# A change to a kernel

A Trainium2 kernel in raw Bass. Each change is traced through the code before it is run; then its result is given, and at the end why.

## The inputs

From the reference program:

~~~python
kernel_name = 'mk_prb_d1_jaxref_r2_6b548a'
_drawn_inputs = setup_inputs
def setup_inputs(seed: int=0):
    np.random.seed(seed)
    _w = jnp.asarray
    def _L0_attn_setup():
        import jax, jax.numpy as jnp
        import numpy as np
        N, B, C = (144, 64, 512)
        H = 16
        P_PER_TASK = 4
        NUM_TASKS = 7
        def _prompt_mask(n, p, num_tasks, dtype):
            P = (num_tasks + 1) * p
            r = jnp.arange(n)[:, None]
            c = jnp.arange(n)[None, :]
            blocked = (c < P) & ~((r < P) & (r >= c // p * p))
            return jnp.where(blocked, -jnp.inf, 0.0).astype(dtype)
        key = jax.random.key(seed)
        k1, k2, k3 = jax.random.split(key, 3)
        x = jax.random.normal(k1, (N, B, C), dtype=jnp.float32)
        Wqkv = jax.random.normal(k2, (3 * C, C), dtype=jnp.float32) * 0.02
        bqkv = jnp.zeros((3 * C,), dtype=jnp.float32)
        Wproj = jax.random.normal(k3, (C, C), dtype=jnp.float32) * 0.02
        bproj = jnp.zeros((C,), dtype=jnp.float32)
        return {'x': x, 'Wqkv': Wqkv, 'bqkv': bqkv, 'Wproj': Wproj, 'bproj': bproj}
    _L0_attn_in = _L0_attn_setup()
    def _L0_ffn_setup():
        import jax, jax.numpy as jnp
        import numpy as np
        FP8_MAX = 448.0
        SCALE = 1.0
        _FP8_DTYPE = getattr(jnp, 'float8_e4m3fn', jnp.float16)
        def quantize_e4m3(t, scale):
            return jnp.clip(t / scale, -FP8_MAX, FP8_MAX).astype(_FP8_DTYPE)
        key = jax.random.key(seed)
        kx, kw = jax.random.split(key)
        B, N, C, F = (8, 2048, 512, 512)
        x = jax.random.normal(kx, (B, N, C), dtype=jnp.float32)
        weight = jax.random.normal(kw, (F, C), dtype=jnp.float32) * 0.02
        bias = jnp.zeros((F,), dtype=jnp.float32)
        return {'x': x, 'weight': weight, 'bias': bias}
    _L0_ffn_in = _L0_ffn_setup()
    _d = {'L0_attn_x': _L0_attn_in['x'], 'L0_attn_Wqkv': _L0_attn_in['Wqkv'], 'L0_attn_bqkv': _L0_attn_in['bqkv'], 'L0_attn_Wproj': _L0_attn_in['Wproj'], 'L0_attn_bproj': _L0_attn_in['bproj'], 'L0_ffn_weight': _L0_ffn_in['weight'], 'L0_ffn_bias': _L0_ffn_in['bias']}
    _x0 = _d['L0_attn_x']
    _d['L0_attn_x'] = jax.random.normal(jax.random.fold_in(jax.random.key(seed), 1), (8, 2048, 512), dtype=_x0.dtype)
    del _x0
    return _d
def setup_inputs(seed=0):
    import zlib
    import numpy as np
    out = dict(_drawn_inputs(seed))
    spreads = {'L0_attn_bqkv': (0.0, 0.1), 'L0_attn_bproj': (0.0, 0.1), 'L0_ffn_bias': (0.0, 0.1)}
    factors = {}
    for name, (base, spread) in spreads.items():
        noise = np.random.default_rng([zlib.crc32(name.encode()), seed]).standard_normal(out[name].shape)
        drawn = base * np.exp(spread * noise) if base else spread * noise
        out[name] = jnp.asarray(drawn.astype(out[name].dtype))
    for name, factor in factors.items():
        out[name] = (out[name] * factor).astype(out[name].dtype)
    return out
~~~

## The kernel

This version passes the check below. Parts that the changes do not touch are left out, as marked.

~~~python
from contextlib import ExitStack
import concourse.bass as bass
from concourse import mybir
F32 = mybir.dt.float32
F16 = mybir.dt.float16
BF16 = mybir.dt.bfloat16
FP8 = mybir.dt.float8e4
I32 = mybir.dt.int32
ALU = mybir.AluOpType
ACT = mybir.ActivationFunctionType
AX_X = mybir.AxisListType.X
AX_XY = mybir.AxisListType.XY
P = 128
N = 8
B = 2048
C = 512
H = 16
D = C // H
KC = C // P
QKV = 3 * C
# ... lines 21 to 23 left out
PAIR = 2 * N
QUAD = 4 * C
UNITS = 12
FP8_MAX = 448.0
CHIP_FP8_MAX = 240.0
L_STATS, L_CENTRE, L_NORM, L_KV, L_Q, L_FIRST, L_QK, L_SHIFT, L_SOFT, L_PV, L_SUM, L_RES, L_SPLIT, L_LIN, L_PROJ = \
    1, 2, 3, 4, 5, 7, 8, 9, 10, 11, 12, 12, 13, 14, 15
XT, OT, PRODS = 4, 2, 4
# ... lines 32 to 51 left out
def live(i, j, lag):
    return not isinstance(i, int) or 0 <= i * PAIR + j - lag < TILES
def at(i, j, first_slot):
    return isinstance(i, int) and (i, j) == (0, first_slot)
# ... lines 56 to 63 left out
def attention_and_fp8_linear(nc, x, Wqkv, bqkv, Wproj, bproj, Wffn, bffn, out):
    x_v = x.rearrange("n (i two b) c -> n i two b c", two=2, b=P)
    out_v = out.rearrange("n (i two b) c -> n i two b c", two=2, b=P)
    with ExitStack() as ctx:
        def sb(name, shape, dt):
            return ctx.enter_context(nc.sbuf_tensor(name, shape, dt))
# ... lines 70 to 73 left out
        wqkv_hi = sb("wqkv_hi", [P, KC, QKV], F16)
        wqkv_lo = sb("wqkv_lo", [P, KC, QKV], F16)
        wproj_hi = sb("wproj_hi", [P, KC, C], F16)
        wproj_lo = sb("wproj_lo", [P, KC, C], F16)
        wffn_q = sb("wffn_q", [P, KC, C], BF16)
        out_bias_rows = sb("out_bias_rows", [P, C], BF16)
        q_bias = sb("q_bias", [P, C], F32)
        k_bias = sb("k_bias", [P, C], F32)
        v_bias_col = sb("v_bias_col", [P, KC], F32)
# ... lines 83 to 92 stand in the diff
        minus_half = sb("minus_half", [P, 1], F32)
        xn = sb("xn", [P, 4, C], F32)
# ... lines 95 to 101 left out
        x8 = sb("x8", [P, 2, C], FP8)
        xT = sb("xT", [P, XT, 2 * KC, P], F16)
        xT8 = sb("xT8", [P, PAIR, KC // 2, P], F16)
        kv = sb("kv", [P, 2 * 2 * N * C], F32)
# ... lines 106 to 108 left out
        prod_qk = sb("prod_qk", [P, 5, C], F32)
        q_first = sb("q_first", [P, C], F32)
        scores = sb("scores", [P, 2, H, N], F32)
        row_max = sb("row_max", [P, 2, H], F32)
        shifted = sb("shifted", [P, 2, H, N], F32)
        exps = sb("exps", [P, 4, H, N], F32)
        row_sum = sb("row_sum", [P, H], F32)
        inv_sum = sb("inv_sum", [P, 4, H], F32)
        probs = sb("probs", [P, 2, H, N], F32)
        prod_pv = sb("prod_pv", [P, PRODS, QUAD], F32)
        o_nat = sb("o_nat", [P, 2, C], F32)
        o16 = sb("o16", [P, 2, 2 * C], F16)
        oT = sb("oT", [P, OT, 2 * KC, P], F16)
# ... lines 122 to 139 stand in the diff
        wproj_loaded = sem("wproj_loaded")
        wffn_loaded = sem("wffn_loaded")
        bqkv_loaded = sem("bqkv_loaded")
        bq_loaded = sem("bq_loaded")
        bk_loaded = sem("bk_loaded")
        v_bias_loaded = sem("v_bias_loaded")
        out_biases_loaded = sem("out_biases_loaded")
        consts_set = sem("consts_set")
        ident_ready = sem("ident_ready")
        amax_steps = sem("amax_steps")
        amax_parts = sem("amax_parts")
        amax_ready = sem("amax_ready")
        scale_steps = sem("scale_steps")
        scales_ready = sem("scales_ready")
        bias_steps = sem("bias_steps")
        bias_rows_ready = sem("bias_rows_ready")
        k_bias_ready = sem("k_bias_ready")
        q_bias_ready = sem("q_bias_ready")
        banks_opened = sem("banks_opened")
        o_split_seen, oT_free_seen, x_hi_q_seen, xT8_free_seen, x_lo_seen, xT_free_seen = (
            sem(n) for n in ("o_split_seen", "oT_free_seen", "x_hi_q_seen", "xT8_free_seen", "x_lo_seen", "xT_free_seen"))
        out_biases_scaled = sem("out_biases_scaled")
        out_bias_summed = sem("out_bias_summed")
        v_bias_split = sem("v_bias_split")
        v_bias_projected = sem("v_bias_projected")
        wffn_clipped = sem("wffn_clipped")
        wffn_halved = sem("wffn_halved")
        q_half_ready = sem("q_half_ready")
        small_ready = sem("small_ready")
        diagonals_ready = sem("diagonals_ready")
        wffn_transposed = sem("wffn_transposed")
        wffn_ready = sem("wffn_ready")
        w_transposed = sem("w_transposed")
        w_hi_ready = sem("w_hi_ready")
        w_ready = sem("w_ready")
        x_loaded = [sem(f"x_loaded{k}") for k in range(4)]
# ... lines 176 to 189 left out
        k_preset, q_preset, proj_preset = (sem(n) for n in ("k_preset", "q_preset", "proj_preset"))
# ... lines 191 to 206 left out
        o_lo_ready = sem("o_lo_ready")
        proj_summed = sem("proj_summed")
# ... lines 209 to 244 stand in the diff
                    sp.dma_start(xs[:, n % 4, :],
                                 x_v[n % N, i + n // PAIR, (n // N) % 2]).then_inc(res_loaded[n % 4], 16)
                if at(i, j, L_SPLIT):
                    sp.wait_ge(v_bias_projected, 1)
                if live(i, j, L_SPLIT):
                    n = j - L_SPLIT
                    after(sp, o_lo_ready, tile_count(i, n))
                    sp.sem_inc(o_split_seen, 1)
                    after(sp, proj_summed, tile_count(i, n - OT))
                    sp.sem_inc(oT_free_seen, 1)
                    sp.dma_start_transpose(oT[:, n % OT, :, :], o16[:, n % 2, :]).then_inc(oT_moved[n % OT], 16)
                if live(i, j, L_NORM):
                    n = j - L_NORM
                    after(sp, x_hi_q_ready, tile_count(i, n))
                    sp.sem_inc(x_hi_q_seen, 1)
# ... lines 260 to 273 left out
            run_slots(sp, slot)
            for k in range(4):
                sp.wait_ge(y_stored[k], 16 * (TILES // 4))
        @block.gpsimd
        def _(pool):
            nc.gpsimd.memset(ident[:, :], 0.0).then_inc(consts_set, 1)
            pool.wait_ge(consts_set, 1)
            nc.gpsimd.affine_select(out=ident[:, :], in_=ident[:, :], compare_op=ALU.not_equal, fill=1.0,
                                    base=0, pattern=[[-1, P]], channel_multiplier=1).then_inc(ident_ready, 1)
# ... lines 283 to 291 stand in the diff
                pool.wait_ge(bias_steps, 2)
                nc.gpsimd.tensor_tensor(bias_rest, b, hi, ALU.subtract).then_inc(bias_steps, 1)
                pool.wait_ge(bias_steps, 3)
                nc.gpsimd.tensor_copy(mid, bias_rest).then_inc(bias_steps, 1)
                pool.wait_ge(bias_steps, 4)
                nc.gpsimd.tensor_tensor(bias_rest, bias_rest, mid, ALU.subtract).then_inc(bias_steps, 1)
# ... lines 298 to 317 stand in the diff
                o = prod_pv[:, u % PRODS, :].rearrange("p (h d m) -> p h d m", d=D, m=4)
                after(pool, probs_ready, tile_count(i, n))
                after(pool, v_kept, tile_count(i, N * (n // N) + m0 + 3))
# ... lines 321 to 329 stand in the diff
                    after(pool, inv_ready, tile_count(i, n))
                    after(pool, pv_multiplied, unit_count(i, last_unit(n - 2)))
                    nc.gpsimd.tensor_tensor(probs[:, n % 2, :, 0:keys], exps[:, n % 4, :, 0:keys],
                                            inv_sum[:, n % 4, :].unsqueeze(2).broadcast_to([P, H, keys]),
                                            ALU.mult).then_inc(probs_ready, 1)
                    products(i, n, *key_units(n)[0])
                if live(i, j, L_SHIFT):
# ... lines 337 to 340 left out
                    nc.gpsimd.tensor_tensor(shifted[:, n % 2, :, 0:keys], scores[:, n % 2, :, 0:keys],
                                            row_max[:, n % 2, :].unsqueeze(2).broadcast_to([P, H, keys]),
                                            ALU.subtract).then_inc(shifted_ready, 1)
# ... lines 344 to 363 left out
                if live(i, j, L_FIRST) and keys_of(j - L_FIRST) == N:
                    n = j - L_FIRST
                    after(pool, q_copied, heavy_count(i, n))
                    after(pool, k_kept, tile_count(i, N * (n // N)))
                    after(pool, qk_reduced, unit_count(i, units_before(n - 1)))
                    nc.gpsimd.tensor_tensor(prod_qk[:, 0, :], q_first[:, :], k_all[:, (n // N) % 2, 0, :],
                                            ALU.mult).then_inc(first_key_multiplied, 1)
                if live(i, j, L_PROJ):
# ... lines 372 to 374 left out
                    nc.gpsimd.tensor_tensor(xs[:, n % 4, :], xs[:, n % 4, :], projected[:, :],
                                            ALU.add).then_inc(y_ready, 1)
# ... lines 377 to 410 stand in the diff
                    after(act, shifted_ready, tile_count(i, n))
                    after(act, probs_ready, tile_count(i, n - 4))
                    nc.scalar.activation(exps[:, n % 4, :, 0:keys], shifted[:, n % 2, :, 0:keys], ACT.Exp,
                                         scale=exp_scale[:, 0:1]).then_inc(exps_ready, 1)
                if live(i, j, L_FIRST) and keys_of(j - L_FIRST) == N:
# ... lines 416 to 418 left out
                    nc.scalar.activation(q_first[:, :], q_ps[n % 4][:, :], ACT.Copy).then_inc(q_copied, 1)
                if live(i, j, L_Q):
                    preset_q(i, j - L_Q)
                if live(i, j, L_CENTRE):
# ... lines 423 to 428 left out
                    nc.scalar.activation(minus_mean[:, :], mean_var[:, r, 0:1], ACT.Copy,
                                         scale=-1.0).then_inc(minus_mean_ready, 1)
# ... lines 431 to 436 left out
                if live(i, j, L_NORM):
# ... lines 438 to 440 left out
                    nc.scalar.activation(xn[:, n % 4, :], xn[:, n % 4, :], ACT.Copy,
                                         scale=rstd[:, n % 2, :]).then_inc(xn_ready, 1)
# ... lines 443 to 447 left out
                if live(i, j, L_NORM):
# ... lines 449 to 453 left out
                    nc.scalar.activation(x8[:, n % 2, :], xn[:, n % 4, :], ACT.Copy,
                                         saturate=False).then_inc(x_hi_q_ready, 1)
                if live(i, j, L_PROJ):
# ... lines 457 to 459 left out
                    nc.scalar.activation(projected[:, :], proj_ps[:, :], ACT.Copy,
                                         scale=out_scale[:, 0:1]).then_inc(proj_scaled, 1)
                if live(i, j, L_LIN):
                    n = j - L_LIN
                    after(act, lin_summed, tile_count(i, n))
                    after(act, proj_preset, tile_count(i, n - 1))
                    nc.scalar.activation(linear16[:, :], lin_ps[:, :], ACT.Copy).then_inc(lin_rounded, 1)
                    if at(i, j, L_LIN):
                        act.wait_ge(out_bias_summed, 1)
                    after(act, lin_rounded, tile_count(i, n))
# ... lines 470 to 475 stand in the diff
                    after(act, k_summed, tile_count(i, n))
                    after(act, qk_multiplied, unit_count(i, UNITS * (g - 1) - 1))
# ... lines 478 to 484 stand in the diff
                    after(act, v_summed, tile_count(i, n))
                    after(act, pv_multiplied, unit_count(i, UNITS * (g - 1) - 1))
                    nc.scalar.activation(v_all[:, g % 2, :, n % N], v_ps[:, :], ACT.Copy).then_inc(v_kept, 1)
# ... lines 488 to 517 stand in the diff
                    last = nc.tensor.matmul(acc[:, :], t[:, tc, :], w[:, c, col:col + 512],
                                            start=first and k == 0, stop=k == len(parts) - 1,
                                            skip_group_check=not first)
                return last
            def wait_for_lin(i, j):
                if live(i, j, L_LIN):
                    n = j - L_LIN
                    after(pe, xT8_moved[n % 2], 16 * ring_count(i, n, 2))
# ... lines 526 to 537 stand in the diff
                if live(i, j, L_PROJ):
                    n = j - L_PROJ
# ... lines 540 to 542 left out
                    nc.tensor.matmul(proj_ps[:, :], ones[:, :], out_bias_rows[:, :], start=False, stop=False,
                                     skip_group_check=True)
                    split_products(proj_ps, oT[:, n % OT, :, :], wproj_hi, wproj_lo, 0, first=False).then_inc(proj_summed, 1)
                if live(i, j, L_LIN) and not live(i, j, L_PROJ):
                    wait_for_lin(i, j)
                if live(i, j, L_LIN):
                    n = j - L_LIN
                    x8_pairs = xT8[:, n % PAIR, :, :].bitcast(FP8).rearrange("p j (t e) -> p j t e", e=2)
                    for c in range(KC):
                        last = nc.tensor.matmul(lin_ps[:, :], x8_pairs[:, c // 2, :, c % 2], wffn_q[:, c, :],
                                                start=c == 0, stop=c == KC - 1)
                    last.then_inc(lin_summed, 1)
                if live(i, j, L_KV):
                    n = j - L_KV
                    t = xT[:, n % XT, :, :]
# ... lines 558 to 563 stand in the diff
                    n = j - L_Q
                    after(pe, q_preset, tile_count(i, n))
                    split_products(q_ps[n % 4], xT[:, n % XT, :, :], wqkv_hi, wqkv_lo, 0,
                                   first=False).then_inc(q_summed, 1)
# ... lines 568 to 617 stand in the diff
                after(dve, qk_reduced, unit_count(i, u - 1))
                shared = keys_of(n) == N and m0 == 0
                row, m1 = (0, m0 + 1) if shared else (1, m0)
                k = k_all[:, (n // N) % 2, m1:m0 + 4, :]
                qb = q_ps[n % 4][:, :].unsqueeze(1).broadcast_to([P, m0 + 4 - m1, C])
                nc.vector.tensor_tensor(prod_qk[:, 1:1 + m0 + 4 - m1, :], qb, k, ALU.mult).then_inc(qk_multiplied, 1)
# ... lines 624 to 626 left out
                after(dve, shifted_ready, tile_count(i, n - 2))
                nc.vector.tensor_reduce(scores[:, n % 2, :, m0:m0 + 4].rearrange("p h m -> p m h"),
# ... lines 629 to 646 stand in the diff
                if live(i, j, L_STATS):
                    n = j - L_STATS
                    after(dve, x_loaded[n % 4], 16 * ring_count(i, n, 4))
                    after(dve, mean_var_ready, tile_count(i, n - 1))
                    nc.vector.bn_stats(stats[:, :], xn[:, n % 4, :]).then_inc(stats_ready, 1)
                    after(dve, minus_mean_ready, tile_count(i, n - 2))
                    after(dve, stats_ready, tile_count(i, n))
                if live(i, j, L_SUM):
                    n = j - L_SUM
                    units = len(key_units(n))
                    place = units_before(n) % PRODS
# ... lines 658 to 702 left out
~~~

## The check

Each version is built for the chip and then run in the instruction-level simulator with its race detector on. The run must end, and the outputs must be finite and agree with the reference within bounds. A version can fail by a data race, a semaphore race, a deadlock, NaN or inf, wrong values, a read of memory that it has not written, or a refusal by the build. The simulator fills memory that was never written with NaN and refuses most reads of bytes that still belong to an earlier tile.

## Change 1, to the kernel above

~~~diff
--- before.py
+++ after.py
@@ -83,10 +83,11 @@
         bqkv_nat = sb("bqkv_nat", [P, QKV // P], F32)
         ones = sb("ones", [P, P], BF16)
         ident = sb("ident", [P, P], F32)
-        amax = sb("amax", [P, 8], F32)
-        scale = sb("scale", [P, 2], F32)
-        unscale = sb("unscale", [P, 2], F32)
-        exponent = sb("exponent", [P, 2], I32)
+        amax = sb("amax", [P, 5], F32)
+        amax_part = sb("amax_part", [P, 4], F32)
+        scale = sb("scale", [P, 4], F32)
+        unscale = sb("unscale", [P, 4], F32)
+        exponent = sb("exponent", [P, 4], I32)
         exp_scale = sb("exp_scale", [P, 1], F32)
         out_scale = sb("out_scale", [P, 1], F32)
         out_unscale = sb("out_unscale", [P, 1], F32)
@@ -122,18 +123,17 @@
         projected = sb("projected", [P, C], F32)
         k_ps, v_ps, lin_ps, proj_ps = (bank(n) for n in ("k_ps", "v_ps", "lin_ps", "proj_ps"))
         q_ps = tuple(bank(f"q_ps{k}") for k in range(4))
-        wqkv_nat = kv[:, 0:6144].rearrange("p (j c) -> p j c", c=C)
-        wproj_nat = kv[:, 6144:8192].rearrange("p (j c) -> p j c", c=C)
-        wffn_nat = kv[:, 8192:10240]
-        clipped = kv[:, 10240:12288]
-        half_w = kv[:, 12288:14336]
-        q_small = kv[:, 14336:14848].bitcast(FP8)
-        q_half_small = kv[:, 14848:15360].bitcast(FP8)
-        q_half = kv[:, 15360:15872].bitcast(FP8)
-        diagonals = kv[:, 15872:16064].bitcast(BF16).rearrange("p (a n) -> p a n", n=P)
-        bo_all, bffn_all = (prod_pv[:, 0, k * C:(k + 1) * C] for k in range(2))
-        bias_rest = prod_pv[:, 1, 0:C]
-        bias_parts = [prod_pv[:, 1, C + k * (C // 2):C + (k + 1) * (C // 2)].bitcast(BF16) for k in range(3)]
+        wqk_nat = kv[:, 4096:8192].rearrange("p (j c) -> p j c", c=C)
+        wv_nat = kv[:, 12288:14336].rearrange("p (j c) -> p j c", c=C)
+        wproj_nat = kv[:, 14336:16384].rearrange("p (j c) -> p j c", c=C)
+        wffn_nat, clipped = (prod_pv[:, k, :] for k in range(2))
+        half_w = prod_qk[:, 0:4, :].rearrange("p m c -> p (m c)")
+        bo_all, bffn_all = (prod_pv[:, 2, k * C:(k + 1) * C] for k in range(2))
+        q_small, q_half_small = (prod_pv[:, 2, (2 + k) * C:(3 + k) * C].bitcast(FP8) for k in range(2))
+        bias_rest = prod_pv[:, 3, 0:C]
+        bias_parts = [prod_pv[:, 3, C + k * (C // 2):C + (k + 1) * (C // 2)].bitcast(BF16) for k in range(3)]
+        q_half = prod_pv[:, 3, 1280:1792].bitcast(FP8)
+        diagonals = prod_pv[:, 3, 1792:1984].bitcast(BF16).rearrange("p (a n) -> p a n", n=P)
         wk_loaded = sem("wk_loaded")
         wv_loaded = sem("wv_loaded")
         wq_loaded = sem("wq_loaded")
@@ -209,36 +209,47 @@
         proj_scaled = sem("proj_scaled")
         y_ready = sem("y_ready")
         banks = (lin_ps, proj_ps, k_ps, v_ps, *q_ps)
-        N_PARTS = 4 * KC
-        def part_bank(w):
-            return banks[(KC + w) % len(banks)]
+        KEYS, VALUES, QUERIES, PROJ = range(4)
+        w_loaded = (wk_loaded, wv_loaded, wq_loaded, wproj_loaded)
+        PART_BANKS = (lin_ps, proj_ps, k_ps, v_ps, *q_ps, lin_ps, proj_ps, q_ps[2], q_ps[3], lin_ps, proj_ps, lin_ps, proj_ps)
+        PART_AFTER = {8: 0, 9: 1, 10: 6, 11: 7, 12: 8, 13: 9, 14: 12, 15: 13}
+        def natural(what, o):
+            return (wqk_nat[:, o, :], wv_nat[:, o, :], wqk_nat[:, KC + o, :], wproj_nat[:, o, :])[what]
+        def whole(what):
+            return (kv[:, 4096:6144], kv[:, 12288:14336], kv[:, 6144:8192], kv[:, 14336:16384])[what]
         def part_place(w):
             what, c = w // KC, w % KC
-            if what == 3:
-                return wproj_hi, wproj_lo, c, 0, 1
-            return wqkv_hi, wqkv_lo, c, (C, 2 * C, 0)[what], 0
+            if what == PROJ:
+                return wproj_hi, wproj_lo, c, 0, what
+            return wqkv_hi, wqkv_lo, c, (C, 2 * C, 0)[what], what
         block = ctx.enter_context(nc.Block())
         @block.sync
         def _(sp):
-            sp.dma_start(wffn_nat.rearrange("p (j c) -> p j c", c=C),
-                         Wffn.rearrange("(j p) c -> p j c", p=P)).then_inc(wffn_loaded, 16)
             Wqkv_v = Wqkv.rearrange("(j p) c -> p j c", p=P)
-            sp.dma_start(wqkv_nat[:, KC:2 * KC], Wqkv_v[:, KC:2 * KC]).then_inc(wk_loaded, 16)
-            sp.dma_start(wqkv_nat[:, 2 * KC:3 * KC], Wqkv_v[:, 2 * KC:3 * KC]).then_inc(wv_loaded, 16)
-            sp.dma_start(wqkv_nat[:, 0:KC], Wqkv_v[:, 0:KC]).then_inc(wq_loaded, 16)
+            def load_x(i, n):
+                sp.dma_start(xn[:, n % 4, :], x_v[n % N, i, n // N]).then_inc(x_loaded[n % 4], 16)
+            load_x(0, 0)
+            load_x(0, 1)
+            sp.dma_start(wqk_nat[:, 0:KC], Wqkv_v[:, KC:2 * KC]).then_inc(wk_loaded, 16)
+            sp.dma_start(bqkv_nat[:, :], bqkv.rearrange("(p j) -> p j", p=P)).then_inc(bqkv_loaded, 16)
+            load_x(0, 2)
+            sp.dma_start(wv_nat, Wqkv_v[:, 2 * KC:3 * KC]).then_inc(wv_loaded, 16)
+            sp.dma_start(k_bias[:, :], bqkv[C:2 * C].partition_broadcast(P)).then_inc(bk_loaded, 16)
+            sp.dma_start(wqk_nat[:, KC:2 * KC], Wqkv_v[:, 0:KC]).then_inc(wq_loaded, 16)
+            sp.dma_start(q_bias[:, :], bqkv[0:C].partition_broadcast(P)).then_inc(bq_loaded, 16)
+            load_x(0, 3)
             sp.dma_start(wproj_nat, Wproj.rearrange("(j p) c -> p j c", p=P)).then_inc(wproj_loaded, 16)
-            sp.dma_start(bqkv_nat[:, :], bqkv.rearrange("(p j) -> p j", p=P)).then_inc(bqkv_loaded, 16)
-            sp.dma_start(k_bias[:, :], bqkv[C:2 * C].partition_broadcast(P)).then_inc(bk_loaded, 16)
-            sp.dma_start(q_bias[:, :], bqkv[0:C].partition_broadcast(P)).then_inc(bq_loaded, 16)
             with nc.allow_non_contiguous_dma(reason="512 numbers, once"):
                 sp.dma_start(v_bias_col[:, :], bqkv[2 * C:3 * C].rearrange("(k p) -> p k", p=P)).then_inc(v_bias_loaded, 16)
             sp.dma_start(bo_all, bproj.partition_broadcast(P)).then_inc(out_biases_loaded, 16)
             sp.dma_start(bffn_all, bffn.partition_broadcast(P)).then_inc(out_biases_loaded, 16)
+            sp.dma_start(wffn_nat.rearrange("p (j c) -> p j c", c=C),
+                         Wffn.rearrange("(j p) c -> p j c", p=P)).then_inc(wffn_loaded, 16)
             def slot(i, j):
-                if live(i, j, 0):
+                if live(i, j, 0) and i * PAIR + j >= 4:
                     n = j
                     after(sp, x_lo_ready, tile_count(i, n - 4))
-                    sp.dma_start(xn[:, n % 4, :], x_v[n % N, i, n // N]).then_inc(x_loaded[n % 4], 16)
+                    load_x(i, n)
                 if live(i, j, L_RES):
                     n = j - L_RES
                     after(sp, y_stored[n % 4], 16 * (ring_count(i, n, 4) - 1))
@@ -283,9 +294,11 @@
             nc.gpsimd.memset(ones[:, :], 1.0).then_inc(consts_set, 1)
             nc.gpsimd.memset(minus_half[:, :], -0.5).then_inc(consts_set, 1)
             nc.gpsimd.memset(out_bias_rows[:, :], 0.0).then_inc(consts_set, 1)
-            pool.wait_ge(amax_parts, 1)
-            nc.gpsimd.partition_all_reduce(amax[:, 6:8], amax[:, 4:6], P,
-                                           bass.bass_isa.ReduceOp.max).then_inc(amax_ready, 1)
+            pool.wait_ge(consts_set, 4)
+            def largest(what):
+                pool.wait_ge(amax_parts, what + 1)
+                nc.gpsimd.partition_all_reduce(amax[:, what:what + 1], amax_part[:, what:what + 1], P,
+                                               bass.bass_isa.ReduceOp.max).then_inc(amax_ready, 1)
             def split_into_rows(b, rows):
                 hi, mid, low = bias_parts
                 nc.gpsimd.tensor_copy(hi, b).then_inc(bias_steps, 1)
@@ -298,20 +311,20 @@
                 pool.wait_ge(bias_steps, 5)
                 nc.gpsimd.tensor_copy(low, bias_rest).then_inc(bias_steps, 1)
                 pool.wait_ge(bias_steps, 6)
-                pool.wait_ge(consts_set, 4)
                 for k, part in enumerate((hi, mid, low)):
                     nc.gpsimd.tensor_copy(rows[32 * k:32 * k + 1, :], part[32 * k:32 * k + 1, :]).then_inc(bias_rows_ready, 1)
                     pool.wait_ge(bias_rows_ready, k + 1)
-            pool.wait_ge(scales_ready, 1)
-            pool.wait_ge(bk_loaded, 16)
-            nc.gpsimd.tensor_scalar(k_bias[:, :], k_bias[:, :], scale[:, 0:1], 1.0, ALU.mult, ALU.mult).then_inc(k_bias_ready, 1)
-            pool.wait_ge(bq_loaded, 16)
-            nc.gpsimd.tensor_scalar(q_bias[:, :], q_bias[:, :], scale[:, 0:1], 1.0, ALU.mult, ALU.mult).then_inc(q_bias_ready, 1)
-            pool.wait_ge(out_biases_loaded, 32)
-            nc.gpsimd.tensor_tensor(bo_all, bo_all, bffn_all, ALU.add).then_inc(bias_steps, 1)
-            pool.wait_ge(bias_steps, 1)
-            nc.gpsimd.tensor_scalar(bo_all, bo_all, out_unscale[:, 0:1], 1.0, ALU.mult,
-                                    ALU.mult).then_inc(out_biases_scaled, 1)
+            def scale_bias(b, loaded, what, ready):
+                pool.wait_ge(scales_ready, what + 1)
+                pool.wait_ge(loaded, 16)
+                nc.gpsimd.tensor_scalar(b[:, :], b[:, :], scale[:, what:what + 1], 1.0, ALU.mult, ALU.mult).then_inc(ready, 1)
+            def scale_out_biases():
+                pool.wait_ge(scales_ready, PROJ + 1)
+                pool.wait_ge(out_biases_loaded, 32)
+                nc.gpsimd.tensor_tensor(bo_all, bo_all, bffn_all, ALU.add).then_inc(bias_steps, 1)
+                pool.wait_ge(bias_steps, 1)
+                nc.gpsimd.tensor_scalar(bo_all, bo_all, out_unscale[:, 0:1], 1.0, ALU.mult,
+                                        ALU.mult).then_inc(out_biases_scaled, 1)
             def products(i, n, u, m0):
                 v = v_all[:, (n // N) % 2, :, m0:m0 + 4].rearrange("p (h d) m -> p h d m", d=D)
                 p = probs[:, n % 2, :, m0:m0 + 4].unsqueeze(2).broadcast_to([P, H, D, 4])
@@ -321,9 +334,23 @@
                 after(pool, pv_summed, unit_count(i, u - PRODS))
                 nc.gpsimd.tensor_tensor(o, v, p, ALU.mult).then_inc(pv_multiplied, 1)
             def slot(i, j):
-                if at(i, j, L_SOFT):
+                if at(i, j, L_KV):
+                    largest(KEYS)
+                    scale_bias(k_bias, bk_loaded, KEYS, k_bias_ready)
+                    largest(VALUES)
+                if at(i, j, L_KV + 1):
+                    largest(QUERIES)
+                    scale_bias(q_bias, bq_loaded, QUERIES, q_bias_ready)
+                if at(i, j, 7):
+                    largest(PROJ)
+                if at(i, j, 9):
+                    scale_out_biases()
+                if at(i, j, 11):
                     pool.wait_ge(out_bias_summed, 1)
                     split_into_rows(bo_all, out_bias_rows)
+                    pool.wait_ge(small_ready, 2)
+                if at(i, j, 13):
+                    pool.wait_ge(wffn_transposed, KC)
                 if live(i, j, L_PV):
                     n = j - L_PV
                     keys = keys_of(n)
@@ -377,34 +404,45 @@
             run_slots(pool, slot)
         @block.scalar
         def _(act):
-            act.wait_ge(ident_ready, 1)
-            for a, factor in enumerate((1.0, 2.0, -2.0)):
-                nc.scalar.activation(diagonals[:, a, :], ident[:, :], ACT.Copy, scale=factor).then_inc(diagonals_ready, 1)
-            act.wait_ge(wffn_clipped, 1)
-            nc.scalar.activation(q_small, clipped, ACT.Copy, saturate=False).then_inc(small_ready, 1)
-            nc.scalar.activation(q_half_small, clipped, ACT.Copy, scale=0.5, saturate=False).then_inc(small_ready, 1)
-            for c in range(KC):
-                act.wait_ge(wffn_transposed, c + 1)
-                nc.scalar.activation(wffn_q[:, c, :], banks[c][:, :], ACT.Copy).then_inc(wffn_ready, 1)
-            act.wait_ge(scales_ready, 1)
             def high_parts(first, last):
                 for w in range(first, last):
-                    hi, _, c, col, which = part_place(w)
+                    hi, _, c, col, what = part_place(w)
+                    act.wait_ge(scales_ready, what + 1)
                     act.wait_ge(w_transposed, w + 1)
-                    nc.scalar.activation(hi[:, c, col:col + 512], part_bank(w)[:, :], ACT.Copy,
-                                         scale=scale[:, which:which + 1]).then_inc(w_hi_ready, 1)
-            high_parts(0, 2 * KC)
+                    nc.scalar.activation(hi[:, c, col:col + 512], PART_BANKS[w][:, :], ACT.Copy,
+                                         scale=scale[:, what:what + 1]).then_inc(w_hi_ready, 1)
+            def keep_wffn(first, last):
+                for c in range(first, last):
+                    act.wait_ge(wffn_transposed, c + 1)
+                    nc.scalar.activation(wffn_q[:, c, :], banks[c % 2][:, :], ACT.Copy).then_inc(wffn_ready, 1)
+            def preset_k():
+                nc.scalar.activation(k_ps[:, :], k_bias[:, :], ACT.Copy).then_inc(k_preset, 1)
             def preset_q(i, n):
                 after(act, qk_multiplied, unit_count(i, last_unit(n - 4)))
+                if i * PAIR + n in (0, 2):
+                    act.wait_ge(q_bias_ready, 1)
+                    act.wait_ge(banks_opened, 2 + n // 2)
                 nc.scalar.activation(q_ps[n % 4][:, :], q_bias[:, :], ACT.Copy).then_inc(q_preset, 1)
             def slot(i, j):
-                if at(i, j, L_NORM):
-                    high_parts(2 * KC, N_PARTS)
                 if at(i, j, L_KV):
-                    act.wait_ge(banks_opened, 1)
-                    act.wait_ge(k_bias_ready, 1)
-                    nc.scalar.activation(k_ps[:, :], k_bias[:, :], ACT.Copy).then_inc(k_preset, 1)
-                    act.wait_ge(q_bias_ready, 1)
+                    high_parts(0, KC)
+                if at(i, j, L_KV + 1):
+                    act.wait_ge(ident_ready, 1)
+                    for a, factor in enumerate((1.0, 2.0, -2.0)):
+                        nc.scalar.activation(diagonals[:, a, :], ident[:, :], ACT.Copy, scale=factor).then_inc(diagonals_ready, 1)
+                if at(i, j, 7):
+                    high_parts(3 * KC, 3 * KC + 2)
+                if at(i, j, 8):
+                    high_parts(3 * KC + 2, 4 * KC)
+                if at(i, j, 9):
+                    act.wait_ge(wffn_clipped, 1)
+                    nc.scalar.activation(q_small, clipped, ACT.Copy, saturate=False).then_inc(small_ready, 1)
+                if at(i, j, 10):
+                    nc.scalar.activation(q_half_small, clipped, ACT.Copy, scale=0.5, saturate=False).then_inc(small_ready, 1)
+                if at(i, j, 12):
+                    keep_wffn(0, 2)
+                if at(i, j, 13):
+                    keep_wffn(2, KC)
                 if live(i, j, L_SOFT):
                     n = j - L_SOFT
                     keys = keys_of(n)
@@ -470,6 +508,11 @@
                     after(act, proj_scaled, tile_count(i, n - 1))
                     nc.scalar.activation(proj_ps[:, :], linear16[:, :], ACT.Copy,
                                          scale=out_unscale[:, 0:1]).then_inc(proj_preset, 1)
+                if at(i, j, L_KV):
+                    act.wait_ge(k_bias_ready, 1)
+                    act.wait_ge(banks_opened, 1)
+                    preset_k()
+                    high_parts(KC, 2 * KC)
                 if live(i, j, L_KV):
                     n = j - L_KV
                     g = n // N
@@ -478,7 +521,9 @@
                     nc.scalar.activation(k_all[:, g % 2, n % N, :], k_ps[:, :], ACT.Copy).then_inc(k_kept, 1)
                 if live(i, j, L_KV) and live(i, j + 1, L_KV):
                     after(act, k_kept, tile_count(i, j - L_KV))
-                    nc.scalar.activation(k_ps[:, :], k_bias[:, :], ACT.Copy).then_inc(k_preset, 1)
+                    preset_k()
+                if at(i, j, L_KV):
+                    high_parts(2 * KC, 3 * KC)
                 if live(i, j, L_KV):
                     n = j - L_KV
                     g = n // N
@@ -488,30 +533,33 @@
             run_slots(act, slot)
         @block.tensor
         def _(pe):
+            def turn_parts(first, last):
+                for w in range(first, last):
+                    what, c = w // KC, w % KC
+                    if w % KC == 0:
+                        pe.wait_ge(w_loaded[what], 16)
+                    if w in PART_AFTER:
+                        pe.wait_ge(w_ready, PART_AFTER[w] + 1)
+                    for o in range(KC):
+                        last_one = nc.tensor.transpose(PART_BANKS[w][:, o * P:(o + 1) * P],
+                                                       natural(what, o)[:, c * P:(c + 1) * P], ident[:, :])
+                    last_one.then_inc(w_transposed, 1)
+            def turn_wffn(first, last):
+                for c in range(first, last):
+                    if c >= 2:
+                        pe.wait_ge(wffn_ready, c - 1)
+                    for o in range(KC):
+                        src = slice(o * C + c // 2 * 2 * P + c % 2, o * C + (c // 2 + 1) * 2 * P, 2)
+                        for a, part in enumerate((q_small, q_half, q_half_small)):
+                            last_one = nc.tensor.matmul(banks[c % 2][:, o * P:(o + 1) * P], part[:, src], diagonals[:, a, :],
+                                                        start=a == 0, stop=a == 2)
+                    last_one.then_inc(wffn_transposed, 1)
+            def open_banks(*opened):
+                for b in opened:
+                    last_one = nc.tensor.matmul(b[:, :], wqkv_hi[:, 0, C:C + P], wqkv_hi[:, 0, C:2 * C], start=True, stop=True)
+                last_one.then_inc(banks_opened, 1)
             pe.wait_ge(ident_ready, 1)
-            pe.wait_ge(diagonals_ready, 3)
-            pe.wait_ge(small_ready, 2)
-            pe.wait_ge(q_half_ready, 1)
-            for c in range(KC):
-                for o in range(KC):
-                    src = slice(o * C + c // 2 * 2 * P + c % 2, o * C + (c // 2 + 1) * 2 * P, 2)
-                    for a, part in enumerate((q_small, q_half, q_half_small)):
-                        last = nc.tensor.matmul(banks[c][:, o * P:(o + 1) * P], part[:, src], diagonals[:, a, :],
-                                                start=a == 0, stop=a == 2)
-                last.then_inc(wffn_transposed, 1)
-            for w in range(N_PARTS):
-                _, _, c, col, which = part_place(w)
-                if w % KC == 0:
-                    pe.wait_ge((wk_loaded, wv_loaded, wq_loaded, wproj_loaded)[w // KC], 16)
-                if len(banks) - KC <= w < len(banks):
-                    pe.wait_ge(wffn_ready, w - (len(banks) - KC) + 1)
-                if w >= len(banks):
-                    pe.wait_ge(w_ready, w - len(banks) + 1)
-                for o in range(4):
-                    nat = wproj_nat[:, o, :] if which else wqkv_nat[:, col // P + o, :]
-                    last = nc.tensor.transpose(part_bank(w)[:, o * P:(o + 1) * P], nat[:, c * P:(c + 1) * P],
-                                               ident[:, :])
-                last.then_inc(w_transposed, 1)
+            turn_parts(0, 2 * KC + 2)
             def split_products(acc, t, w_hi, w_lo, col, first=True):
                 parts = [(c, w, c) for c in range(KC) for w in (w_hi, w_lo)] + [(KC + c, w_hi, c) for c in range(KC)]
                 for k, (tc, w, c) in enumerate(parts):
@@ -526,12 +574,26 @@
                     after(pe, lin_rounded, tile_count(i, n - 1))
             def slot(i, j):
                 if at(i, j, L_KV):
-                    pe.wait_ge(w_ready, N_PARTS)
-                    for b in (k_ps, *q_ps):
-                        last = nc.tensor.matmul(b[:, :], wqkv_hi[:, 0, 0:P], wqkv_hi[:, 0, 0:512], start=True, stop=True)
-                    last.then_inc(banks_opened, 1)
-                if at(i, j, L_KV + 1):
+                    pe.wait_ge(w_ready, KC)
+                    open_banks(k_ps)
+                if at(i, j, L_KV + 2):
+                    pe.wait_ge(w_ready, 3 * KC)
+                    open_banks(q_ps[2], q_ps[3])
+                if at(i, j, 7):
+                    turn_parts(3 * KC, 3 * KC + 2)
+                if at(i, j, 8):
+                    turn_parts(3 * KC + 2, 4 * KC)
+                if at(i, j, 11):
+                    pe.wait_ge(out_bias_summed, 1)
+                    pe.wait_ge(diagonals_ready, 3)
+                    pe.wait_ge(q_half_ready, 1)
+                    pe.wait_ge(small_ready, 2)
+                    turn_wffn(0, 2)
+                if at(i, j, 12):
+                    turn_wffn(2, KC)
+                if at(i, j, 10):
                     pe.wait_ge(v_bias_split, 1)
+                    pe.wait_ge(w_ready, 4 * KC)
                     split_products(proj_ps, oT[:, 0, :, :], wproj_hi, wproj_lo, 0).then_inc(v_bias_projected, 1)
                 if at(i, j, L_PROJ):
                     pe.wait_ge(bias_rows_ready, 3)
@@ -558,6 +620,10 @@
                     after(pe, xT_moved[n % XT], 16 * ring_count(i, n, XT))
                     after(pe, k_preset, tile_count(i, n))
                     split_products(k_ps, t, wqkv_hi, wqkv_lo, C, first=False).then_inc(k_summed, 1)
+                    if at(i, j, L_KV):
+                        turn_parts(2 * KC + 2, 3 * KC)
+                        pe.wait_ge(w_ready, 2 * KC)
+                        open_banks(q_ps[0], q_ps[1])
                     after(pe, v_kept, tile_count(i, n - 1))
                     split_products(v_ps, t, wqkv_hi, wqkv_lo, 2 * C).then_inc(v_summed, 1)
                 if live(i, j, L_Q):
@@ -568,50 +634,48 @@
             run_slots(pe, slot)
         @block.vector
         def _(dve):
-            dve.wait_ge(wffn_loaded, 16)
-            nc.vector.tensor_scalar(clipped, wffn_nat, CHIP_FP8_MAX, -CHIP_FP8_MAX, ALU.min,
-                                    ALU.max).then_inc(wffn_clipped, 1)
-            nc.vector.tensor_scalar(half_w, wffn_nat, 0.5, FP8_MAX / 2, ALU.mult, ALU.min).then_inc(wffn_halved, 1)
-            dve.wait_ge(wffn_halved, 1)
-            nc.vector.tensor_scalar(q_half, half_w, -FP8_MAX / 2, None, ALU.max, saturate=False).then_inc(q_half_ready, 1)
-            for a, (loaded, place) in enumerate(((wk_loaded, KC), (wv_loaded, 2 * KC), (wq_loaded, 0))):
-                dve.wait_ge(loaded, 16)
-                nc.vector.tensor_reduce(amax[:, a:a + 1], wqkv_nat[:, place:place + KC].rearrange("p j c -> p (j c)"),
-                                        AX_X, ALU.max, apply_absolute_value=True).then_inc(amax_steps, 1)
-            dve.wait_ge(wproj_loaded, 16)
-            nc.vector.tensor_reduce(amax[:, 5:6], wproj_nat.rearrange("p j c -> p (j c)"), AX_X, ALU.max,
-                                    apply_absolute_value=True).then_inc(amax_steps, 1)
-            dve.wait_ge(bqkv_loaded, 16)
-            nc.vector.tensor_reduce(amax[:, 3:4], bqkv_nat[:, :], AX_X, ALU.max,
-                                    apply_absolute_value=True).then_inc(amax_steps, 1)
-            dve.wait_ge(amax_steps, 3)
-            nc.vector.tensor_reduce(amax[:, 4:5], amax[:, 0:3], AX_X, ALU.max).then_inc(amax_steps, 1)
-            dve.wait_ge(amax_steps, 6)
-            nc.vector.scalar_tensor_tensor(out=amax[:, 4:5], in0=amax[:, 3:4], scalar=1.0 / 256,
-                                           in1=amax[:, 4:5], op0=ALU.mult, op1=ALU.max).then_inc(amax_parts, 1)
-            dve.wait_ge(amax_ready, 1)
-            nc.vector.tensor_scalar(amax[:, 6:8], amax[:, 6:8], 2.0 ** -50, None, ALU.max).then_inc(scale_steps, 1)
-            dve.wait_ge(scale_steps, 1)
-            nc.vector.tensor_scalar(exponent[:, :], amax[:, 6:8].bitcast(I32), 0x7F800000, None,
-                                    ALU.bitwise_and).then_inc(scale_steps, 1)
-            dve.wait_ge(scale_steps, 2)
-            nc.vector.tensor_scalar(scale[:, :].bitcast(I32), exponent[:, :], -1.0, 259.0 * 2 ** 23,
-                                    ALU.mult, ALU.add).then_inc(scale_steps, 1)
-            nc.vector.tensor_scalar(unscale[:, :].bitcast(I32), exponent[:, :], 5.0 * 2 ** 23, None,
-                                    ALU.subtract).then_inc(scale_steps, 1)
-            dve.wait_ge(scale_steps, 4)
-            nc.vector.tensor_tensor(out_scale[:, :], unscale[:, 0:1], unscale[:, 1:2], ALU.mult).then_inc(scale_steps, 1)
-            nc.vector.tensor_tensor(out_unscale[:, :], scale[:, 0:1], scale[:, 1:2], ALU.mult).then_inc(scale_steps, 1)
-            nc.vector.scalar_tensor_tensor(out=exp_scale[:, :], in0=unscale[:, 0:1], scalar=float(D) ** -0.5,
-                                           in1=unscale[:, 0:1], op0=ALU.mult, op1=ALU.mult).then_inc(scales_ready, 1)
+            def largest_of_rows(what):
+                dve.wait_ge(w_loaded[what], 16)
+                nc.vector.tensor_reduce(amax_part[:, what:what + 1], whole(what), AX_X, ALU.max,
+                                        apply_absolute_value=True).then_inc(amax_steps, 1)
+                if what == KEYS:
+                    dve.wait_ge(bqkv_loaded, 16)
+                    nc.vector.tensor_reduce(amax[:, 4:5], bqkv_nat[:, :], AX_X, ALU.max,
+                                            apply_absolute_value=True).then_inc(amax_steps, 1)
+                dve.wait_ge(amax_steps, what + 2)
+                nc.vector.scalar_tensor_tensor(out=amax_part[:, what:what + 1], in0=amax[:, 4:5],
+                                               scalar=0.0 if what == PROJ else 1.0 / 256,
+                                               in1=amax_part[:, what:what + 1], op0=ALU.mult, op1=ALU.max).then_inc(amax_parts, 1)
+            def scale_of(what):
+                a = slice(what, what + 1)
+                done = 4 * what
+                dve.wait_ge(amax_ready, what + 1)
+                nc.vector.tensor_scalar(amax[:, a], amax[:, a], 2.0 ** -50, None, ALU.max).then_inc(scale_steps, 1)
+                dve.wait_ge(scale_steps, done + 1)
+                nc.vector.tensor_scalar(exponent[:, a], amax[:, a].bitcast(I32), 0x7F800000, None,
+                                        ALU.bitwise_and).then_inc(scale_steps, 1)
+                dve.wait_ge(scale_steps, done + 2)
+                nc.vector.tensor_scalar(unscale[:, a].bitcast(I32), exponent[:, a], 5.0 * 2 ** 23, None,
+                                        ALU.subtract).then_inc(scale_steps, 1)
+                nc.vector.tensor_scalar(scale[:, a].bitcast(I32), exponent[:, a], -1.0, 259.0 * 2 ** 23,
+                                        ALU.mult, ALU.add).then_inc(scale_steps, 1)
+                dve.wait_ge(scale_steps, done + 4)
+                if what == QUERIES:
+                    nc.vector.scalar_tensor_tensor(out=exp_scale[:, :], in0=unscale[:, KEYS:KEYS + 1], scalar=float(D) ** -0.5,
+                                                   in1=unscale[:, a], op0=ALU.mult, op1=ALU.mult).then_inc(scales_ready, 1)
+                elif what == PROJ:
+                    nc.vector.tensor_tensor(out_scale[:, :], unscale[:, VALUES:VALUES + 1], unscale[:, a], ALU.mult)
+                    nc.vector.tensor_tensor(out_unscale[:, :], scale[:, VALUES:VALUES + 1], scale[:, a],
+                                            ALU.mult).then_inc(scales_ready, 1)
+                else:
+                    dve.sem_inc(scales_ready, 1)
             def low_parts(first, last):
                 for w in range(first, last):
-                    hi, lo, c, col, which = part_place(w)
+                    hi, lo, c, col, what = part_place(w)
                     dve.wait_ge(w_hi_ready, w + 1)
-                    nc.vector.scalar_tensor_tensor(out=lo[:, c, col:col + 512], in0=part_bank(w)[:, :],
-                                                   scalar=scale[:, which:which + 1], in1=hi[:, c, col:col + 512],
+                    nc.vector.scalar_tensor_tensor(out=lo[:, c, col:col + 512], in0=PART_BANKS[w][:, :],
+                                                   scalar=scale[:, what:what + 1], in1=hi[:, c, col:col + 512],
                                                    op0=ALU.mult, op1=ALU.subtract).then_inc(w_ready, 1)
-            low_parts(0, KC)
             def scores_of_unit(i, n, u, m0):
                 after(dve, q_summed, tile_count(i, n))
                 after(dve, k_kept, tile_count(i, N * (n // N) + m0 + 3))
@@ -629,18 +693,42 @@
                                         prod_qk[:, row:row + 4, :].rearrange("p m (h d) -> p m h d", d=D), AX_X,
                                         ALU.add).then_inc(qk_reduced, 1)
             def slot(i, j):
-                if at(i, j, L_NORM):
-                    low_parts(KC, N_PARTS)
-                if at(i, j, L_KV):
+                if at(i, j, 3):
+                    largest_of_rows(KEYS)
+                if at(i, j, 4):
+                    scale_of(KEYS)
+                    largest_of_rows(VALUES)
+                    low_parts(0, KC)
+                if at(i, j, 5):
+                    scale_of(VALUES)
+                    largest_of_rows(QUERIES)
+                    low_parts(KC, 2 * KC)
+                    scale_of(QUERIES)
+                    low_parts(2 * KC, 3 * KC)
+                if at(i, j, 6):
+                    largest_of_rows(PROJ)
+                if at(i, j, 7):
+                    scale_of(PROJ)
+                    low_parts(3 * KC, 3 * KC + 2)
+                    dve.wait_ge(wffn_loaded, 16)
+                    nc.vector.tensor_scalar(clipped, wffn_nat, CHIP_FP8_MAX, -CHIP_FP8_MAX, ALU.min,
+                                            ALU.max).then_inc(wffn_clipped, 1)
+                    nc.vector.tensor_scalar(half_w, wffn_nat, 0.5, FP8_MAX / 2, ALU.mult, ALU.min).then_inc(wffn_halved, 1)
+                    dve.wait_ge(wffn_halved, 1)
+                    nc.vector.tensor_scalar(q_half, half_w, -FP8_MAX / 2, None, ALU.max,
+                                            saturate=False).then_inc(q_half_ready, 1)
+                if at(i, j, 8):
+                    low_parts(3 * KC + 2, 4 * KC)
+                if at(i, j, 9):
                     dve.wait_ge(v_bias_loaded, 16)
                     v_bias = v_bias_col[:, :].unsqueeze(2).broadcast_to([P, KC, P])
-                    dve.wait_ge(scales_ready, 1)
-                    nc.vector.tensor_scalar(oT[:, 0, 0:KC, :], v_bias, scale[:, 0:1], None, ALU.mult).then_inc(scale_steps, 1)
-                    dve.wait_ge(scale_steps, 7)
+                    nc.vector.tensor_scalar(oT[:, 0, 0:KC, :], v_bias, scale[:, VALUES:VALUES + 1], None,
+                                            ALU.mult).then_inc(scale_steps, 1)
+                    dve.wait_ge(scale_steps, 17)
                     nc.vector.scalar_tensor_tensor(out=oT[:, 0, KC:2 * KC, :], in0=v_bias,
-                                                   scalar=scale[:, 0:1], in1=oT[:, 0, 0:KC, :],
+                                                   scalar=scale[:, VALUES:VALUES + 1], in1=oT[:, 0, 0:KC, :],
                                                    op0=ALU.mult, op1=ALU.subtract).then_inc(v_bias_split, 1)
-                if at(i, j, L_KV + 1):
+                if at(i, j, 10):
                     dve.wait_ge(v_bias_projected, 1)
                     dve.wait_ge(out_biases_scaled, 1)
                     nc.vector.tensor_tensor(bo_all, proj_ps[:, :], bo_all, ALU.add).then_inc(out_bias_summed, 1)
~~~

### Trace

1. Hunks, in order.
- Scratch: `amax` becomes 5 columns, `amax_part` is new, and `scale`, `unscale`, `exponent` get 4 columns.
- Overlays: q/k weights at kv 4096:8192, v at 12288:14336, proj at 14336:16384. wffn and `clipped` go to prod_pv 0 and 1, `half_w` to prod_qk rows 0:4, fp8 pieces and biases to prod_pv 2 and 3.
- Tables `PART_BANKS`, `PART_AFTER`, `natural`, `whole`.
- SP: tiles 0 to 3 of x are loaded early, wffn last, and the slot load is guarded by `i * PAIR + j >= 4`.
- Pool: `largest`, `scale_bias`, `scale_out_biases` at slots 4, 5, 7, 9; `split_into_rows` and waits at slots 11 and 13.
- ACT: `high_parts`, diagonals, `keep_wffn`, presets spread over slots 4 to 13.
- PE: `turn_parts`, `turn_wffn`, `open_banks`, and the v-bias projection at slot 10.
- DVE: `largest_of_rows`, `scale_of`, `low_parts`, fp8 work over slots 3 to 10.

2. Counts on DVE. `amax_steps`: KEYS gives 2 and waits 2; VALUES 3, QUERIES 4, PROJ 5 match `what + 2`. `scale_steps`: four per call, so 16 after PROJ, and the v-bias op makes 17, matching `wait_ge(scale_steps, 17)`. `scales_ready`: KEYS and VALUES by `dve.sem_inc`, issued after `wait_ge(scale_steps, done + 4)`, so the data has completed. `out_scale` carries no increment, but the next op on the same FIFO engine raises `scales_ready`.

3. Does slot 4/5 deadlock? Pool `largest(KEYS)` needs DVE slot 3. DVE `scale_of(KEYS)` needs that. ACT `high_parts(0, 4)` needs scales_ready 1 and PE's first turns. DVE `low_parts(0, 4)` gives w_ready 4. PE's preamble w=8 needs w_ready 1 and w=9 needs 2, both supplied. PE slot 4 opens k_ps, ACT presets k, then parts 4 to 7 wait for scales_ready 2, which DVE slot 5 supplies from Pool slot 4. PE sums k, then turns parts 10 and 11 after w_ready 7 and 8. ACT keeps k and takes parts 8 to 11 under scales_ready 3, for which Pool slot 5 needs only DVE slot 5. PE then opens q_ps 0 and 1 after w_ready 8. No cycle appears.

4. Bank reuse of parts. w=8,9 replace parts 0,1; w=10,11 replace 6,7; w=12,13 replace 8,9; w=14,15 replace 12,13. Each `PART_AFTER[w] + 1` counts exactly the part replaced, and `w_ready` rises in part order.

5. Query presets. n=0 at slot 5 waits banks_opened 2, n=2 at slot 7 waits 3; PE's third opening is at slot 6. With a symbolic `i`, `i * PAIR + n in (0, 2)` and the SP guard depend on how the builder compares such values. That is not shown, and nothing is concluded from it.

6. Overlays in prod_pv. Pool's units 0 to 3 are written in slots 11 to 14. Before slot 11's product Pool waits `out_bias_summed` (a DVE op after both readers of `wffn_nat`) and `small_ready` 2, the last reader of `clipped`. At slot 13 it waits `wffn_transposed` 4, after which PE is done with `q_small`, `q_half_small`, `q_half` and diagonals. Sizes: `q_half` 512 words hold 2048 fp8; diagonals 192 words hold 384 bf16. `bias_parts` end at 1280, where `q_half` begins.

7. `half_w` against `prod_qk[:, 1:5]` in slot 8: both are DVE, and slot 7's wait on `stats_ready` follows the `q_half` op in the same FIFO. The kv overlays are the second group's places if `k_all` and `v_all` split kv in halves, whose lines are left out; tile 8 is kept only in slot 12, after the turns of slot 8.

8. Does PE's first linear matmul, slot 14, wait for all of `wffn_q`? The old PE wait reached wffn_ready 4; the new one only reaches 2 (`c - 1` for c=3). But PE slot 13 waits `q_preset` for tile 8, which ACT issues in slot 13 after `keep_wffn(2, KC)`. ACT is strict FIFO, so parts 2 and 3 are kept first. Ordered.

9. Now the written-bits of each bank that accumulates without start. k_ps: opened after part 2 over 512 columns. q_ps 0 to 3: opened after parts 4, 5, 10, 11. For proj_ps, what sets its bits? `split_products(proj_ps, oT[:, 0, :, :], wproj_hi, wproj_lo, 0)` with `first=True` at slot 10 starts over all 512 columns, so bits are set everywhere. Formerly this was the last use before tile 0.

10. After it, slot 11 runs `turn_wffn(0, 2)` and slot 12 `turn_wffn(2, KC)`. `banks[c % 2]` is proj_ps for c=1 and c=3. Each `o` writes 128 columns with `start=a == 0`. The Trainium skill's PSUM page states that such a start clears the bits of the whole 2 KiB bank on the quadrants written, then sets only its own columns. For c=3: o=0 leaves bits on 0:128, o=1 on 128:256 only, o=2 on 256:384, o=3 on 384:512. At the end columns 0:384 of proj_ps have clear bits. The data of each o survives, so `wffn_q` itself is right.

11. Is proj_ps opened again before tile 0? PE slots 13 and 14 touch k, q, v and lin banks only. The slot 15 lines are `pe.wait_ge(bias_rows_ready, 3)` and then, in `live(i, j, L_PROJ)`, three lines left out followed by the matmul of `ones` and `out_bias_rows` with `start=False`. No printed line opens it, and an opening in those three lines after `proj_preset` would wipe the preset itself.

12. At slot 14 ACT writes `proj_ps` with `linear16` times `out_unscale`. ACT writes do not change the bits. At slot 15 the ones matmul covers 512 columns: columns 384:512 add to the preset, columns 0:384 overwrite it. The linear contribution of tile 0 is lost there; attention projection and biases remain. That matmul then sets every bit, so tiles 1 onward are right.

13. Size of the error: weights of spread 0.02 over 512 inputs give a linear term near 0.45 for normalised x. The first 128 rows miss it in 384 columns, with finite numbers throughout.

14. Weighing. Races and deadlock found no printed support; the symbolic comparisons stay open. The proj_ps bits follow on every schedule, since PE runs slot 10 before 11 and 12. The forecast is a run that ends, with finite but wrong values in tile 0.

Verdict before the run: it gives wrong values (chance of passing: 9 in 100).

### Result

The version failed with a data race.

~~~text
RaceCondition: Single-core race (core 0)
READ(wqkv_lo) without proper synchronization with prior op WRITE(wqkv_lo) which is DVE instruction #37, but this READ is only synchronized with DVE instructions through #36.
Prior Instruction I-19341 : DVE TensorScalarPtr wait:S[w_hi_ready]>=9 out=[dt.float16@wqkv_lo_set:[[6144, 128], [1, 512]]] in=[dt.float32@lin_ps_set:[[512, 128], [1, 512]], dt.float32@scale_set+2:[[4, 128], [1, 1]], dt.float16@wqkv_hi_set:[[6144, 128], [1, 512]]] op0=AluOpType.mult reverse0=False op1=AluOpType.subtract reverse1=False apply_transpose=False is_tensor_scalar_addr=False is_scalar_tensor_tensor=True is_tensor_tensor_scan=False negate_second_output=False  update:S[w_ready]++1
Current Instruction I-11416 :  PE Matmult out=[dt.float32@q_ps0_set:[[512, 128], [1, 512]]] in=[dt.float16@wqkv_lo_set:[[6144, 128], [1, 512]], dt.float16@xT_set:[[4096, 128], [1, 128]]] start_tensor_calc=False stop_tensor_calc=False tile_size=(128, 128) tile_position=(0, 0) 
  Fi
~~~

## Trying a fix

The message pairs a DVE write of `wqkv_lo` with a PE read. `w_hi_ready>=9` is `w + 1` for w=8, the first query part; the matmul into `q_ps0` is tile 0's `split_products` in slot 5. That read is covered only through DVE #36; the write is #37. The end is cut. PE's last `w_ready` wait there is for `2 * KC`, 8; `q_preset` brings in the query scale, not its low parts. The `3 * KC` wait comes in slot 6. The change dropped the all-parts wait. Twelve parts must precede these products, so the wait goes there; keys, values and projection already have theirs. Separately, steps 9 to 12 hold: `proj_ps` lacks an opening after `turn_wffn`. It is reopened after `wffn_ready` 4, and ACT waits for that before its preset.

~~~diff
--- before.py
+++ after.py
@@ -505,4 +505,5 @@
                     if at(i, j, L_LIN):
                         act.wait_ge(out_bias_summed, 1)
+                        act.wait_ge(banks_opened, 4)
                     after(act, lin_rounded, tile_count(i, n))
                     after(act, proj_scaled, tile_count(i, n - 1))
@@ -596,4 +597,7 @@
                     pe.wait_ge(w_ready, 4 * KC)
                     split_products(proj_ps, oT[:, 0, :, :], wproj_hi, wproj_lo, 0).then_inc(v_bias_projected, 1)
+                if at(i, j, L_LIN):
+                    pe.wait_ge(wffn_ready, KC)
+                    open_banks(proj_ps)
                 if at(i, j, L_PROJ):
                     pe.wait_ge(bias_rows_ready, 3)
@@ -630,4 +634,6 @@
                     n = j - L_Q
                     after(pe, q_preset, tile_count(i, n))
+                    if at(i, j, L_Q):
+                        pe.wait_ge(w_ready, 3 * KC)
                     split_products(q_ps[n % 4], xT[:, n % XT, :, :], wqkv_hi, wqkv_lo, 0,
                                    first=False).then_inc(q_summed, 1)
~~~

`w_ready` 12 comes from DVE slot 5, fed by ACT and PE slot 4 and Pool slot 5, none of which needs PE slot 5, so the wait can end. The fourth opening follows ACT's slot 13 reads; the preset follows the opening, so all 512 columns of tile 0 accumulate. Earlier `banks_opened` waits still count one to three in PE order. The left-out uses of constants and the symbolic comparisons remain the main risk. Chance of passing: 77 in 100.

The patched version passed the check.

The run confirms that the reported race is gone and that the patched version ends with agreeing outputs; it was not run on a chip. The query wait cures the fault and makes the `3 * KC` wait of slot 6 redundant. PE gives up starting the first query sum before part 11 is ready; the wait could also stand at the head of slot 5. No run tested the `proj_ps` hunks alone.

## Why change 1 failed

The rule is in the message, and the Trainium skill's overview says that engines synchronize only through semaphores. The passing kernel protected the query sum with `pe.wait_ge(w_ready, N_PARTS)` in slot 4, one wait for every part. The waits on ACT's work do not replace it here: DVE writes the low parts, and by the message PE is covered only up to the DVE instruction before the first query one. A chip could read `wqkv_lo` before it is written, so it could be harmed too (not run).

The trace in hindsight. Step 3 stopped at "PE then opens q_ps 0 and 1 after w_ready 8. No cycle appears." It looked for deadlock and did not follow PE to the slot 5 query sum. Step 4 counted `w_ready` only for bank reuse, and step 5 checked only the presets' waits. Setting `L_Q` = 5 beside `L_KV + 2` = 6 would have shown four low parts, 8 to 11, with no wait. Step 14's "Races and deadlock found no printed support" is therefore false. Its forecast of a run that ends is false too: the check reported the race.

Steps 9 to 12 name a second fault that holds by the printed code and the skill's written-bits rule. Three lines of PE's slot 15 are left out, so it holds only if none of them opens `proj_ps`. The first run stopped before showing it, and the patched version reopens the bank, so no run shows it alone.

To carry over. When one wait for all prepared weights is split into staged waits, list each engine's first read of every hi and lo piece and check that its earlier waits, directly or through what another engine has waited for, reach the count of that piece's writer. A preset from the engine that wrote the hi part does not cover the lo part unless that engine has waited for it, directly or through what another engine has waited for.
